# Splitting the query-send semaphore by part, moving part of the key-stack preparation from the Pool engine to the Activation engine, and reordering the SP, Pool, Activation and PE turns

A Trainium2 kernel in raw Bass, reviewed for correctness before it was run.

## The reference

~~~python
import numpy as np
import jax
import jax.numpy as jnp
def _softmax(x, axis=-1):
    return jax.nn.softmax(x, axis=axis)
def _gelu(x):
    return jax.nn.gelu(x, approximate=True)
def _silu(x):
    return jax.nn.silu(x)
def _sigmoid(x):
    return jax.nn.sigmoid(x)
def _layernorm(x, axis=-1, eps=1e-05):
    m = jnp.mean(x, axis=axis, keepdims=True)
    v = jnp.var(x, axis=axis, keepdims=True)
    return (x - m) / jnp.sqrt(v + eps)
def _scatter_add(tgt, idx, src, axis=0):
    return tgt.at[idx].add(src)
def _segment_sum(src, seg, n):
    return jax.ops.segment_sum(src, seg, n)
kernel_name = 'mk_decoder_preln_d1_seqx_r8_87e9a8'
def setup_inputs(seed: int=0):
    np.random.seed(seed)
    _w = jnp.asarray
    def _rec_inputs():
        import jax
        import jax.numpy as jnp
        _rk = jax.random.key(seed)
        x = -0.000125 + 0.9999 * jax.random.normal(jax.random.fold_in(_rk, 1), (8, 128, 512), jnp.float32)
        _lenS = 128 - jax.random.randint(jax.random.fold_in(_rk, 7), (8,), 0, max(1, 128 // 4) + 1, jnp.int32)
        _lenS2 = 128 - jax.random.randint(jax.random.fold_in(_rk, 8), (8,), 0, max(1, 128 // 4) + 1, jnp.int32)
        _ctx_4096P = jax.random.normal(jax.random.fold_in(_rk, 11), (8, 16, 512), jnp.float32)
        _ctx_4096c = jax.random.dirichlet(jax.random.fold_in(_rk, 511), 0.3 * jnp.ones((16,), jnp.float32), (8, 128))
        _ctx_4096t = jnp.einsum('bsk,bkd->bsd', _ctx_4096c, _ctx_4096P)
        _ctx_4096t = _ctx_4096t * jax.lax.rsqrt(jnp.mean(jnp.square(_ctx_4096t)) + 1e-12) * 0.953939
        ctx_4096 = -1.52775e-05 + 0.999936 * (_ctx_4096t + 0.3 * jax.random.normal(jax.random.fold_in(_rk, 611), (8, 128, 512), jnp.float32))
        return (x, ctx_4096)
    x, ctx_4096 = _rec_inputs()
    def _L0_attn_setup():
        import math
        import jax, jax.numpy as jnp
        import numpy as np
        NUM_HEADS = 32
        HIDDEN = 512
        HEAD_DIM = HIDDEN // NUM_HEADS
        NEG_INF = -1e+30
        def _alibi_slopes(n: int) -> jnp.ndarray:
            cp2 = 2 ** math.floor(math.log2(n))
            base = 2.0 ** (-2.0 ** (-(math.log2(cp2) - 3)))
            slopes = base ** np.arange(1, cp2 + 1, dtype=np.float64)
            if cp2 != n:
                extra_base = 2.0 ** (-2.0 ** (-(math.log2(2 * cp2) - 3)))
                rem = min(cp2, n - cp2)
                extra = extra_base ** np.arange(1, 1 + 2 * rem, 2, dtype=np.float64)
                slopes = np.concatenate([slopes, extra])
            return jnp.asarray(slopes, dtype=jnp.float32)
        key = jax.random.key(seed)
        k1, k2, k3 = jax.random.split(key, 3)
        B, S = (2, 256)
        hidden_states = jax.random.normal(k1, (B, S, HIDDEN), dtype=jnp.float32)
        Wqkv = jax.random.normal(k2, (HIDDEN, NUM_HEADS * HEAD_DIM + 2 * HEAD_DIM), dtype=jnp.float32) * 0.02
        Wo = jax.random.normal(k3, (HIDDEN, HIDDEN), dtype=jnp.float32) * 0.02
        return {'hidden_states': hidden_states, 'Wqkv': Wqkv, 'Wo': Wo}
    _L0_attn_all = _L0_attn_setup()
    _L0_attn_in = {k: v for k, v in _L0_attn_all.items() if k in ('Wqkv', 'Wo')}
    del _L0_attn_all
    def _L0_xattn_setup():
        import jax, jax.numpy as jnp
        import numpy as np
        H = 8
        C = 2
        def _autocorrelation(Q, K, V):
            B, L, D = Q.shape
            d = D // H
            q = Q.reshape(B, L, H, d).transpose(0, 2, 1, 3)
            k = K.reshape(B, L, H, d).transpose(0, 2, 1, 3)
            v = V.reshape(B, L, H, d).transpose(0, 2, 1, 3)
            qf = jnp.fft.fft(q, axis=2)
            kf = jnp.fft.fft(k, axis=2)
            corr = jnp.fft.ifft(qf * jnp.conj(kf), axis=2).real
            topk = int(C * np.log(L))
            w, idx = jax.lax.top_k(corr.transpose(0, 1, 3, 2), topk)
            w = jax.nn.softmax(w, axis=-1)
            pos = jnp.arange(L)[:, None]
            out = jnp.zeros_like(v)
            for i in range(topk):
                g = jnp.minimum(idx[:, :, None, :, i] + pos, L - 1)
                out = out + w[:, :, None, :, i] * jnp.take_along_axis(v, g, axis=2)
            return out.transpose(0, 2, 1, 3).reshape(B, L, D)
        key = jax.random.key(seed)
        k1, k2, k3 = jax.random.split(key, 3)
        B, L, D = (16, 64, 512)
        Q = jax.random.normal(k1, (B, L, D), dtype=jnp.float32)
        K = jax.random.normal(k2, (B, L, D), dtype=jnp.float32)
        V = jax.random.normal(k3, (B, L, D), dtype=jnp.float32)
        return {'Q': Q, 'K': K, 'V': V}
    _L0_xattn_all = _L0_xattn_setup()
    _L0_xattn_in = {k: v for k, v in _L0_xattn_all.items() if k in ()}
    del _L0_xattn_all
    def _L0_ffn_setup():
        import jax, jax.numpy as jnp
        import numpy as np
        IN_F = 512
        OUT_F = 512
        RANK = 8
        NUM_EXPERTS = 64
        TOP_K = 16
        ROUTER_DIM = 16
        ALPHA = 32
        SCALING = ALPHA / TOP_K
        BOTTLENECK = NUM_EXPERTS * RANK
        key = jax.random.key(seed)
        ks = jax.random.split(key, 5)
        x = jax.random.normal(ks[0], (4, 512, IN_F), dtype=jnp.float32)
        bound_a = float(np.sqrt(6.0 / IN_F))
        A_w = jax.random.uniform(ks[1], (BOTTLENECK, IN_F), jnp.float32, -bound_a, bound_a)
        B_w = jax.random.normal(ks[2], (OUT_F, BOTTLENECK), dtype=jnp.float32) * 0.02
        Wq_w = jax.random.normal(ks[3], (ROUTER_DIM, IN_F), dtype=jnp.float32) * 0.02
        keys = jax.random.normal(ks[4], (NUM_EXPERTS, ROUTER_DIM), dtype=jnp.float32) * 0.01
        return {'x': x, 'A_w': A_w, 'B_w': B_w, 'Wq_w': Wq_w, 'keys': keys}
    _L0_ffn_all = _L0_ffn_setup()
    _L0_ffn_in = {k: v for k, v in _L0_ffn_all.items() if k in ('A_w', 'B_w', 'Wq_w', 'keys')}
    del _L0_ffn_all
    return {'x': x, 'ctx_4096': ctx_4096, 'L0_attn_Wqkv': _L0_attn_in['Wqkv'], 'L0_attn_Wo': _L0_attn_in['Wo'], 'L0_ffn_A_w': _L0_ffn_in['A_w'], 'L0_ffn_B_w': _L0_ffn_in['B_w'], 'L0_ffn_Wq_w': _L0_ffn_in['Wq_w'], 'L0_ffn_keys': _L0_ffn_in['keys']}
def reference(x, ctx_4096, L0_attn_Wqkv, L0_attn_Wo, L0_ffn_A_w, L0_ffn_B_w, L0_ffn_Wq_w, L0_ffn_keys):
    import jax
    import jax.numpy as jnp
    def _L0_attn_ref(hidden_states, Wqkv, Wo):
        import math
        import jax, jax.numpy as jnp
        import numpy as np
        NUM_HEADS = 32
        HIDDEN = 512
        HEAD_DIM = HIDDEN // NUM_HEADS
        NEG_INF = -1e+30
        def _alibi_slopes(n: int) -> jnp.ndarray:
            cp2 = 2 ** math.floor(math.log2(n))
            base = 2.0 ** (-2.0 ** (-(math.log2(cp2) - 3)))
            slopes = base ** np.arange(1, cp2 + 1, dtype=np.float64)
            if cp2 != n:
                extra_base = 2.0 ** (-2.0 ** (-(math.log2(2 * cp2) - 3)))
                rem = min(cp2, n - cp2)
                extra = extra_base ** np.arange(1, 1 + 2 * rem, 2, dtype=np.float64)
                slopes = np.concatenate([slopes, extra])
            return jnp.asarray(slopes, dtype=jnp.float32)
        B, S, H = hidden_states.shape
        nH, d = (NUM_HEADS, HEAD_DIM)
        scale = d ** (-0.5)
        qkv = hidden_states @ Wqkv
        q = qkv[..., :nH * d].reshape(B, S, nH, d)
        k = qkv[..., nH * d:nH * d + d]
        v = qkv[..., nH * d + d:]
        scores = jnp.einsum('bqhd,bkd->bhqk', q, k) * scale
        pos_q = jnp.arange(S)[:, None]
        pos_k = jnp.arange(S)[None, :]
        slopes = _alibi_slopes(nH)
        alibi = slopes[:, None, None] * (pos_k - pos_q).astype(jnp.float32)
        causal = pos_k <= pos_q
        scores = jnp.where(causal[None, None], scores + alibi[None], NEG_INF)
        probs = jax.nn.softmax(scores, axis=-1)
        attn = jnp.einsum('bhqk,bkd->bqhd', probs, v).reshape(B, S, H)
        return attn @ Wo
    def _L0_xattn_ref(Q, K, V):
        import jax, jax.numpy as jnp
        import numpy as np
        H = 8
        C = 2
        def _autocorrelation(Q, K, V):
            B, L, D = Q.shape
            d = D // H
            q = Q.reshape(B, L, H, d).transpose(0, 2, 1, 3)
            k = K.reshape(B, L, H, d).transpose(0, 2, 1, 3)
            v = V.reshape(B, L, H, d).transpose(0, 2, 1, 3)
            qf = jnp.fft.fft(q, axis=2)
            kf = jnp.fft.fft(k, axis=2)
            corr = jnp.fft.ifft(qf * jnp.conj(kf), axis=2).real
            topk = int(C * np.log(L))
            w, idx = jax.lax.top_k(corr.transpose(0, 1, 3, 2), topk)
            w = jax.nn.softmax(w, axis=-1)
            pos = jnp.arange(L)[:, None]
            out = jnp.zeros_like(v)
            for i in range(topk):
                g = jnp.minimum(idx[:, :, None, :, i] + pos, L - 1)
                out = out + w[:, :, None, :, i] * jnp.take_along_axis(v, g, axis=2)
            return out.transpose(0, 2, 1, 3).reshape(B, L, D)
        return _autocorrelation(Q, K, V)
    def _L0_ffn_ref(x, A_w, B_w, Wq_w, keys):
        import jax, jax.numpy as jnp
        import numpy as np
        IN_F = 512
        OUT_F = 512
        RANK = 8
        NUM_EXPERTS = 64
        TOP_K = 16
        ROUTER_DIM = 16
        ALPHA = 32
        SCALING = ALPHA / TOP_K
        BOTTLENECK = NUM_EXPERTS * RANK
        q = jnp.einsum('bsd,rd->bsr', x, Wq_w)
        scores = jnp.einsum('bsr,er->bse', q, keys)
        top_vals, top_idx = jax.lax.top_k(scores, TOP_K)
        top_w = jax.nn.softmax(top_vals, axis=-1)
        gate = jnp.sum(jax.nn.one_hot(top_idx, NUM_EXPERTS, dtype=top_w.dtype) * top_w[..., None], axis=-2)
        z = jnp.einsum('bsd,nd->bsn', x, A_w)
        z = z.reshape(*z.shape[:-1], NUM_EXPERTS, RANK)
        z_gated = (z * gate[..., None]).reshape(*z.shape[:-2], BOTTLENECK)
        out = jnp.einsum('bsn,on->bso', z_gated, B_w) * SCALING
        return out
    x = x + _L0_attn_ref(_layernorm(x, axis=-1), L0_attn_Wqkv, L0_attn_Wo)
    x = x + _L0_xattn_ref(_layernorm(x, axis=-1), ctx_4096, ctx_4096)
    x = x + _L0_ffn_ref(_layernorm(x, axis=-1), L0_ffn_A_w, L0_ffn_B_w, L0_ffn_Wq_w, L0_ffn_keys)
    return x
_drawn_inputs = setup_inputs
def setup_inputs(seed=0):
    import zlib
    import numpy as np
    out = dict(_drawn_inputs(seed))
    spreads = {}
    factors = {}
    for name, (base, spread) in spreads.items():
        noise = np.random.default_rng([zlib.crc32(name.encode()), seed]).standard_normal(out[name].shape)
        drawn = base * np.exp(spread * noise) if base else spread * noise
        out[name] = jnp.asarray(drawn.astype(out[name].dtype))
    for name, factor in factors.items():
        out[name] = (out[name] * factor).astype(out[name].dtype)
    return out
~~~

## The kernel before

This version passed the check below.

Parts that the change does not touch are left out, as marked.

~~~python
from contextlib import ExitStack
import concourse.bass as bass
from concourse import mybir
F32 = mybir.dt.float32
F32R = mybir.dt.float32r
BF16 = mybir.dt.bfloat16
ALU = mybir.AluOpType
ACT = mybir.ActivationFunctionType
AX = mybir.AxisListType
NB, S, D = 8, 128, 512
NC = D // 128
HEADS, HD = 32, 16
HC = 128 // HD
EXPERTS, RANK, RDIM = 64, 8, 16
TAPS, TOPK = 9, 16
SCALING = 32.0 / TOPK
EPS = 1e-5
LOW = -3.0e38
PICKED = -1.0e38
(FWD, GV, GWD, CR1, CR2, EI1, EI2, OI1, OI2, IDENT) = range(10)
NMATS = 10
BY_QUERY = (0, 1, 2, 0, 1, 3, 2, 0)
BY_KEY = (0, 1, 6)
NCONST = 6
PAIRS = [(0, 0), (0, 1), (0, 2), (1, 0), (1, 1), (2, 0)]
QROWS = len(PAIRS) * HD
KROWS = QROWS + 5
JORDER = [0, 2, 4, 6, 1, 3, 5, 7]
def decoder_layer(nc, x, ctx_in, wqkv, wo, a_t, b_t, wq_t, keys_t, mats, pos, slope, rank_l, rank_r, blockmask, parts, ones_pad, identb, causal, sum_k, sum_v, out):
    st = ExitStack()
    with st:
        def sb(name, shape, dt=F32):
            return st.enter_context(nc.sbuf_tensor(name, shape, dt))
        def pb(name, dt=F32):
            return st.enter_context(nc.psum_tensor(name, [128, 512], dt))
        def sem(name):
            return st.enter_context(nc.semaphore(name))
# ... lines 38 to 97 left out
        po1 = sb("po1", [128, D]); po2 = sb("po2", [128, D])
        stats3 = sb("stats3", [128, 6]); mv3 = sb("mv3", [128, 2]); ve3 = sb("ve3", [128, 1]); rstd3 = sb("rstd3", [128, 1])
        hn = sb("hn", [128, D])
        h_t = sb("h_t", [128, NC, S])
        h_h = [sb(f"h_h{h}", [128, NC, S], F32R) for h in range(2)]
        rq_t = sb("rq_t", [128, S])
        sc = sb("sc", [128, EXPERTS]); sc2 = sb("sc2", [128, EXPERTS]); sc3 = sb("sc3", [128, EXPERTS])
        st8a = sb("st8a", [128, 8]); st8b = sb("st8b", [128, 8]); negs = sb("negs", [128, 1])
        esc = sb("esc", [128, EXPERTS]); gate = sb("gate", [128, EXPERTS]); gsum = sb("gsum", [128, 1]); grec = sb("grec", [128, 1])
        gate2 = sb("gate2", [128, EXPERTS])
        zg = sb("zg", [128, D])
        zg_h = [sb(f"zg_h{h}", [128, NC, S], F32R) for h in range(2)]
        q_dram = nc.dram_tensor("q_parts", (3, 128, NC * S), BF16).ap()
        P = [pb(f"bank{i}") for i in range(8)]
        names = """held in_ident in_rank in_x0 in_x in_ctx in_last in_mat in_wqkv in_wo in_wa in_wb in_wr in_small tab_ready const_ready
            stat1 mvr1 vadd1 rstdr1 xn_ready xnT_ps xnT_ready q_ps qhi_ready q1_ready qf_ready qrest_ready q2_ready q3_ready kv4_ps kv_ps kvt_ready khi_ready kf_ready kstep k_rows2r kstack_ready kb_ready v_ready q_sent q_stacked attn_f attn_hi hT_hi hT_lo zgT_hi wsplit mctx_ready ctx_hi ctx_ready
            ql_ps ql_max maxT_ps nmax_ready rank_ready kl_ps exp_ready pv_ps den_ps rsum_ready attn_ready wo_ps a_done
            stat2 mvr2 vadd2 rstdr2 qn_ready fq_ps fctx_ps fv_ready gv_ready pr_ready corr_ps corr_ready top_a top_b ecorr_ready wtap_step wtap_ready
            wT_ps wT_ready fw_ps pe_ready fwo_ps po_ready inv_ps b_done
            stat3 mvr3 vadd3 rstdr3 hn_ready hT_ps hT_ready z_ps rq_ps rq_ready sc_ps sc_ready top_c esc_ready gate_step zg_ready zgT_ps zgT_ready
            ffn_ps c_done out_done""".split()
        s = {n: sem(n) for n in names}
        def hold(eng, name, value):
            eng.wait_ge(s[name], value)
            if not isinstance(value, int):
                eng.sem_inc(s["held"], 1)
        def freed(eng, name, value, alone=False):
            if not isinstance(value, int) or value > 0:
                if alone:
                    hold(eng, name, value)
                else:
                    eng.wait_ge(s[name], value)
        block = st.enter_context(nc.Block())
        def turns(eng, body):
# ... lines 132 to 139 left out
        def _(sp):
# ... lines 141 to 143 left out
            for dst, src in ((maskt, causal), (positions, pos), (slopes, slope), (bmask, blockmask), (idb, identb), (sel_k, sum_k),
                             (sel_v, sum_v)):
                sp.dma_start(dst[:, :], src).then_inc(s["in_small"], 16)
            sp.dma_start(rank_lhs[:, :], rank_l).then_inc(s["in_rank"], 16)
            sp.dma_start(q_stack[QROWS:QROWS + 3, :, :, :], rank_r).then_inc(s["in_rank"], 16)
            sp.dma_start(part_mask[:, :], parts).then_inc(s["in_rank"], 16)
            sp.dma_start(onesp[:, :, :], ones_pad).then_inc(s["in_rank"], 16)
            sp.dma_start(stage[:, :, :], wo.rearrange("(k p) n -> p k n", p=128)).then_inc(s["in_wo"], 16)
            sp.dma_start(mat[:, 0:IDENT, :], mats[:, 0:IDENT, :]).then_inc(s["in_mat"], 16)
            sp.dma_start(x_all[:, 1:NB, :], x[1:NB].rearrange("b t d -> t b d")).then_inc(s["in_x"], 16)
            sp.wait_ge(s["const_ready"], NCONST)
            sp.dma_start(w_rq[:, :, 0:RDIM], wq_t.rearrange("(k p) n -> p k n", p=128)).then_inc(s["in_wr"], 16)
            for k in range(NC):
                sp.dma_start(w_keys[32 * k:32 * k + RDIM, :], keys_t).then_inc(s["in_wr"], 16)
            def body(a, b, c):
                if a is not None:
                    freed(sp, "ctx_ready", a, alone=True)
                    sp.dma_start(ctx_raw[:, :], ctx_in[bass.ds(a, 1)].rearrange("b t d -> (b t) d")).then_inc(s["in_ctx"], 16)
                    freed(sp, "fv_ready", a * 4, alone=True)
                    sp.dma_start(ctx_last[:, :], ctx_in[bass.ds(a, 1), S - 1, :]).then_inc(s["in_last"], 16)
                    freed(sp, "q_stacked", a * 96, alone=True)
                    for n, ready in enumerate(("q1_ready", "q2_ready", "q3_ready")):
                        hold(sp, ready, a * 2 + 2 if n == 0 else a + 1)
                        sp.dma_start(q_dram[n], q_part[n][:, :]).then_inc(s["q_sent"], 16)
                    freed(sp, "kl_ps", a * 8, alone=True)
                    hold(sp, "q_sent", a * 48 + 48)
                    for n, (qp, _) in enumerate(PAIRS):
                        sp.dma_start(q_stack[n * HD:(n + 1) * HD, :, :, :], q_dram[qp].rearrange("(j d) n -> d j n", d=HD)
                                     ).then_inc(s["q_stacked"], 16)
                    hold(sp, "nmax_ready", a * 2 + 1)
                    sp.dma_start(q_stack[QROWS + 3:QROWS + 4, :, :, :], nm_hi[:, :]).then_inc(s["rank_ready"], 16)
                    hold(sp, "nmax_ready", a * 2 + 2)
                    sp.dma_start(q_stack[QROWS + 4:QROWS + 5, :, :, :], nm_lo[:, :]).then_inc(s["rank_ready"], 16)
                    if isinstance(a, int) and a == 0:
                        sp.wait_ge(s["wsplit"], 2)
                        sp.dma_start(stage[:, :, :], a_t.rearrange("(k p) n -> p k n", p=128)).then_inc(s["in_wa"], 16)
                    if isinstance(a, int) and a == 1:
                        sp.wait_ge(s["wsplit"], 4)
                        sp.dma_start(stage[:, :, :], b_t.rearrange("(k p) n -> p k n", p=128)).then_inc(s["in_wb"], 16)
                if c is not None:
                    hold(sp, "c_done", c + 1)
                    sp.dma_start(out[bass.ds(c, 1)].rearrange("b t d -> (b t) d"), x_all[:, c, :]).then_inc(s["out_done"], 16)
            turns(sp, body)
            sp.wait_ge(s["out_done"], 16 * NB)
        @block.gpsimd
        def _(pool):
# ... lines 190 to 195 left out
            def rstd(n, mvr, vadd, rstdr, mv, ve, rs):
                hold(pool, mvr, n + 1)
                pool.tensor_scalar(ve[:, :], mv[:, 1:2], EPS, None, ALU.add).then_inc(s[vadd], 1)
                pool.wait_ge(s[vadd], n + 1)
                pool.tensor_tensor(rs[:, :], ve[:, :], half_neg[:, :], ALU.pow).then_inc(s[rstdr], 1)
            def split_context(n):
                freed(pool, "fctx_ps", n * 2, alone=True)
                hold(pool, "in_ctx", n * 16 + 16)
                pool.tensor_copy(ctx_h[0][:, :], ctx_raw[:, :]).then_inc(s["ctx_hi"], 1)
                pool.wait_ge(s["ctx_hi"], n + 1)
                pool.tensor_tensor(ctx_h[1][:, :], ctx_raw[:, :], ctx_h[0][:, :].bitcast(F32), ALU.subtract).then_inc(s["ctx_ready"], 1)
            def body(a, b, c):
                if a is not None:
                    pool.wait_ge(s["khi_ready"], a + 1)
                    freed(pool, "ql_ps", a * 8)
                    pool.tensor_tensor(kb_hi[:, :, :], k_hi[:, :].bitcast(F32).rearrange("p (o t) -> p o t", o=1).broadcast_to([128, HC, S]),
                                       bmask[:, :].rearrange("p (j o) -> p j o", o=1).broadcast_to([128, HC, S]),
                                       ALU.mult).then_inc(s["kb_ready"], 1)
                if c is not None:
                    pool.wait_ge(s["hT_ready"], c + 1)
                    freed(pool, "z_ps", c, alone=True)
                    pool.tensor_tensor(h_h[1][:, :, :], h_t[:, :, :], h_h[0][:, :, :].bitcast(F32),
                                       ALU.subtract).then_inc(s["hT_lo"], 1)
                if a is not None:
                    pool.wait_ge(s["q1_ready"], a * 2 + 2)
                    pool.wait_ge(s["qf_ready"], a * 2 + 2)
                    freed(pool, "q3_ready", a)
                    pool.tensor_tensor(q_rest[:, :], q_f[:, :], q_part[0][:, :], ALU.subtract).then_inc(s["qrest_ready"], 1)
                    hold(pool, "qrest_ready", a + 1)
                    freed(pool, "q_sent", a * 48, alone=True)
                    pool.tensor_copy(q_part[1][:, :], q_rest[:, :]).then_inc(s["q2_ready"], 1)
                if b is not None:
                    rstd(b, "mvr2", "vadd2", "rstdr2", mv2, ve2, rstd2)
                if a is not None:
                    pool.wait_ge(s["q2_ready"], a + 1)
                    pool.tensor_tensor(q_part[2][:, :], q_rest[:, :], q_part[1][:, :], ALU.subtract).then_inc(s["q3_ready"], 1)
                if a is not None:
                    hold(pool, "kf_ready", a + 1)
                    pool.tensor_copy(k_part[0][:, :], k_f[:, :]).then_inc(s["kstep"], 1)
                    pool.wait_ge(s["kstep"], a * 8 + 1)
                    pool.tensor_tensor(k_rest[:, :], k_f[:, :], k_part[0][:, :], ALU.subtract).then_inc(s["kstep"], 1)
                    hold(pool, "kstep", a * 8 + 2)
                    pool.tensor_copy(k_part[1][:, :], k_rest[:, :]).then_inc(s["kstep"], 1)
                    pool.wait_ge(s["kstep"], a * 8 + 3)
                    pool.tensor_tensor(k_part[2][:, :], k_rest[:, :], k_part[1][:, :], ALU.subtract).then_inc(s["kstep"], 1)
                    pool.wait_ge(s["kstep"], a * 8 + 4)
                    for n in range(3):
                        pool.tensor_tensor(k_rows[n][:, :], k_part[n][:, :], part_mask[:, n:n + 1].broadcast_to([128, S]),
                                           ALU.mult).then_inc(s["kstep"], 1)
                    pool.wait_ge(s["kstep"], a * 8 + 7)
                    pool.tensor_tensor(k_rows01[:, :], k_rows[0][:, :], k_rows[1][:, :], ALU.add).then_inc(s["kstep"], 1)
                    pool.tensor_tensor(k_rows2r[:, :], k_rows[2][:, :], rank_lhs[:, :], ALU.add).then_inc(s["k_rows2r"], 1)
                    pool.wait_ge(s["kstep"], a * 8 + 8)
                    pool.wait_ge(s["k_rows2r"], a + 1)
                    freed(pool, "kl_ps", a * 8)
                    pool.tensor_tensor(k_stack[:, :], k_rows01[:, :], k_rows2r[:, :], ALU.add).then_inc(s["kstack_ready"], 1)
                if isinstance(a, int) and a == 1:
                    pool.wait_ge(s["wsplit"], 3)
                    pool.tensor_tensor(w_a[1][:, :, :], stage[:, :, :], w_a[0][:, :, :].bitcast(F32), ALU.subtract).then_inc(s["wsplit"], 1)
                if isinstance(a, int) and a == 2:
                    pool.wait_ge(s["wsplit"], 5)
                    pool.tensor_tensor(w_b[1][:, :, :], stage[:, :, :], w_b[0][:, :, :].bitcast(F32), ALU.subtract).then_inc(s["wsplit"], 1)
                if a is not None:
                    rstd(a + 1, "mvr1", "vadd1", "rstdr1", mv1, ve1, rstd1)
                    split_context(a)
                if isinstance(a, int) and a == 0:
                    pool.wait_ge(s["mctx_ready"], 1)
                    pool.tensor_tensor(mctx[1][:, :, :], mat[:, FWD:FWD + 2, :], mctx[0][:, :, :].bitcast(F32), ALU.subtract).then_inc(s["mctx_ready"], 1)
                    pool.wait_ge(s["wsplit"], 1)
                    pool.tensor_tensor(w_o[1][:, :, :], stage[:, :, :], w_o[0][:, :, :].bitcast(F32), ALU.subtract).then_inc(s["wsplit"], 1)
                if b is not None:
                    rstd(b, "mvr3", "vadd3", "rstdr3", mv3, ve3, rstd3)
            pool.wait_ge(s["const_ready"], NCONST)
            rstd(0, "mvr1", "vadd1", "rstdr1", mv1, ve1, rstd1)
            pool.wait_ge(s["in_small"], 16 * 7)
            pool.wait_ge(s["in_rank"], 16 * 4)
            turns(pool, body)
        @block.scalar
        def _(act):
            def copy(dst, src):
                return act.activation(dst, src, ACT.Copy)
            def body(a, b, c):
                if a is not None:
                    act.wait_ge(s["xnT_ps"], a + 1)
                    freed(act, "kv_ps", a)
                    copy(xn_t[:, :, :], P[0][:, :]).then_inc(s["xnT_ready"], 1)
                if b is not None:
                    act.wait_ge(s["fctx_ps"], b * 2 + 1)
                    freed(act, "pe_ready", b)
                    copy(fv[:, :], P[5][:, :]).then_inc(s["fv_ready"], 1)
                if a is not None:
                    act.wait_ge(s["kv4_ps"], a + 1)
                    freed(act, "v_ready", a * 2)
                    copy(kv_t[:, :], P[0][:, 0:S]).then_inc(s["kvt_ready"], 1)
                if b is not None:
                    copy(fvx[0:64, :], P[5][64:128, :]).then_inc(s["fv_ready"], 1)
                    copy(fvx[64:128, :], P[5][0:64, :]).then_inc(s["fv_ready"], 1)
                if a is not None:
                    act.wait_ge(s["kv_ps"], a + 1)
                    copy(k_hi[:, :], P[0][:, S:2 * S]).then_inc(s["khi_ready"], 1)
                    copy(k_f[:, :], P[0][:, S:2 * S]).then_inc(s["kf_ready"], 1)
                if b is not None:
                    act.wait_ge(s["in_last"], b * 16 + 16)
                    act.wait_ge(s["fv_ready"], b * 4 + 3)
                    copy(fvx[0:1, :], ctx_last[:, :]).then_inc(s["fv_ready"], 1)
                    act.wait_ge(s["attn_f"], b + 1)
                    copy(attn_h[0][:, :], rsum[:, :]).then_inc(s["attn_hi"], 1)
                def q_half(half):
                    ch = slice(half * 2 * S, half * 2 * S + 2 * S)
                    act.wait_ge(s["q_ps"], a * 2 + half + 1)
                    act.activation(q_hi[:, 2 * half:2 * half + 2, :], P[1 + half][:, 0:2 * S], ACT.Copy, scale=HD ** -0.5).then_inc(s["qhi_ready"], 1)
                    if half == 0:
                        freed(act, "qrest_ready", a)
                        freed(act, "q_sent", a * 48)
                    act.activation(q_f[:, ch], P[1 + half][:, 0:2 * S], ACT.Copy, scale=HD ** -0.5).then_inc(s["qf_ready"], 1)
                    act.activation(q_part[0][:, ch], P[1 + half][:, 0:2 * S], ACT.Copy, scale=HD ** -0.5).then_inc(s["q1_ready"], 1)
                if a is not None:
                    q_half(0)
                if c is not None:
                    act.wait_ge(s["hT_ps"], c + 1)
                    freed(act, "z_ps", c)
                    copy(h_h[0][:, :, :], P[6][:, :]).then_inc(s["hT_hi"], 1)
                    copy(h_t[:, :, :], P[6][:, :]).then_inc(s["hT_ready"], 1)
                if a is not None:
                    q_half(1)
                if c is not None:
                    act.wait_ge(s["rq_ps"], c + 1)
                    copy(rq_t[:, :], P[6][:, 0:S]).then_inc(s["rq_ready"], 1)
                    act.wait_ge(s["sc_ps"], c + 1)
                    copy(sc[:, :], P[6][:, 128:128 + EXPERTS]).then_inc(s["sc_ready"], 1)
                if isinstance(a, int) and a == 0:
                    act.wait_ge(s["in_wo"], 16)
                    copy(w_o[0][:, :, :], stage[:, :, :]).then_inc(s["wsplit"], 1)
                    act.wait_ge(s["in_mat"], 16)
                    copy(mctx[0][:, :, :], mat[:, FWD:FWD + 2, :]).then_inc(s["mctx_ready"], 1)
                if isinstance(a, int) and a == 1:
                    act.wait_ge(s["in_wa"], 16)
                    copy(w_a[0][:, :, :], stage[:, :, :]).then_inc(s["wsplit"], 1)
                if c is not None:
                    act.wait_ge(s["top_c"], c * 6 + 2)
                    act.activation(esc[:, :], sc[:, :], ACT.Exp, bias=negs[:, :]).then_inc(s["esc_ready"], 1)
                if c is not None:
                    act.wait_ge(s["zgT_ps"], c + 1)
                    copy(zg_h[0][:, :, :], P[6][:, :]).then_inc(s["zgT_hi"], 1)
                if b is not None:
                    freed(act, "po_ready", b)
                    act.wait_ge(s["fctx_ps"], b * 2 + 2)
                    copy(gv[:, :], P[5][:, :]).then_inc(s["gv_ready"], 1)
                    copy(gvx[0:64, :], P[5][64:128, :]).then_inc(s["gv_ready"], 1)
                    copy(gvx[64:128, :], P[5][0:64, :]).then_inc(s["gv_ready"], 1)
                if b is not None:
                    act.wait_ge(s["corr_ps"], b + 1)
                    freed(act, "wtap_step", b * 3)
                    copy(corr[:, :, :], P[4][:, :]).then_inc(s["corr_ready"], 1)
                if b is not None:
                    act.wait_ge(s["top_a"], b * 5 + 5)
# ... lines 352 to 360 left out
                if b is not None:
                    act.wait_ge(s["wT_ps"], b + 1)
                    copy(wtap_t[:, :], P[4][:, :]).then_inc(s["wT_ready"], 1)
                if isinstance(a, int) and a == 1:
                    act.wait_ge(s["in_wb"], 16)
                    copy(w_b[0][:, :, :], stage[:, :, :]).then_inc(s["wsplit"], 1)
            turns(act, body)
        @block.vector
        def _(dve):
            def moments(n, src, stats, mv, stat, mvr):
                dve.bn_stats(stats[:, :], src).then_inc(s[stat], 1)
                hold(dve, stat, n + 1)
                dve.bn_aggr(mv[:, :], stats[:, :]).then_inc(s[mvr], 1)
            def normalize(n, dst, src, mv, rs, rstdr, ready):
                dve.wait_ge(s[rstdr], n + 1)
                dve.tensor_scalar(dst, src, mv[:, 0:1], rs[:, 0:1], ALU.subtract, ALU.mult).then_inc(s[ready], 1)
            def row_max(a, n):
                dve.wait_ge(s["ql_ps"], a * 8 + n + 1)
# ... lines 379 to 387 left out
            def router_gates(c):
# ... lines 389 to 394 left out
                dve.wait_ge(s["top_c"], c * 6 + 6)
                dve.tensor_reduce(gsum[:, :], gate[:, :], AX.X, ALU.add).then_inc(s["gate_step"], 1)
                dve.wait_ge(s["gate_step"], c * 3 + 1)
                dve.reciprocal(grec[:, :], gsum[:, :]).then_inc(s["gate_step"], 1)
# ... lines 399 to 406 left out
            def delays(b):
# ... lines 408 to 426 left out
                dve.wait_ge(s["wtap_step"], b * 3 + 1)
                dve.tensor_reduce(wsum[:, :], wtap[:, :, :], AX.X, ALU.add).then_inc(s["wtap_step"], 1)
                dve.wait_ge(s["wtap_step"], b * 3 + 2)
                dve.reciprocal(wrec[:, :], wsum[:, :]).then_inc(s["wtap_step"], 1)
# ... lines 431 to 433 left out
            def body(a, b, c):
                if a is not None:
                    dve.wait_ge(s["kf_ready"], a + 1)
                    for par in range(2):
                        dve.tensor_copy(vpad[:, par, HD * par:HD * par + HD], P[0][:, 2 * S:2 * S + HD]).then_inc(s["v_ready"], 1)
                if a is not None:
                    for n in range(3):
# ... lines 441 to 445 left out
                if b is not None:
                    dve.wait_ge(s["wo_ps"], b + 1)
                    dve.tensor_tensor(x_all[:, b, :], x_all[:, b, :], P[3][:, :], ALU.add).then_inc(s["a_done"], 1)
                    hold(dve, "a_done", b + 1)
                    moments(b, x_all[:, b, :], stats2, mv2, "stat2", "mvr2")
# ... lines 451 to 464 left out
                if a is not None:
# ... lines 466 to 469 left out
                    dve.scalar_tensor_tensor(out=nm_lo[:, :], in0=P[2][0:HEADS, 0:S], scalar=-1.0, in1=nm_hi[:, :],
                                             op0=ALU.mult, op1=ALU.subtract).then_inc(s["nmax_ready"], 1)
                if c is not None:
                    dve.wait_ge(s["zgT_hi"], c + 1)
                    dve.tensor_tensor(zg_h[1][:, :, :], P[6][:, :].rearrange("p (c t) -> p c t", c=NC), zg_h[0][:, :, :].bitcast(F32),
                                      ALU.subtract).then_inc(s["zgT_ready"], 1)
                if a is not None:
                    if isinstance(a, int) and a == 0:
# ... lines 478 to 481 left out
                if a is not None:
                    dve.wait_ge(s["xnT_ps"], a + 1)
                    normalize(a + 1, xn[:, :], x_all[:, a + 1, :], mv1, rstd1, "rstdr1", "xn_ready")
                if c is not None:
                    dve.wait_ge(s["ffn_ps"], c + 1)
                    dve.tensor_tensor(x_all[:, c, :], x_all[:, c, :], P[7][:, :], ALU.add).then_inc(s["c_done"], 1)
                if b is not None:
                    dve.wait_ge(s["fw_ps"], b + 1)
                    dve.tensor_tensor(pr1[:, :], P[4][:, :], fv[:, :], ALU.mult)
                    dve.tensor_tensor(pr2[:, :], P[4][:, :], fvx[:, :], ALU.mult).then_inc(s["pe_ready"], 1)
                    dve.wait_ge(s["fwo_ps"], b + 1)
                    dve.wait_ge(s["gv_ready"], b * 3 + 3)
# ... lines 494 to 499 left out
                if b is not None:
                    dve.wait_ge(s["inv_ps"], b + 1)
                    dve.tensor_tensor(x_all[:, b, :], x_all[:, b, :], P[4][:, :], ALU.add).then_inc(s["b_done"], 1)
                if b is not None:
                    hold(dve, "b_done", b + 1)
                    moments(b, x_all[:, b, :], stats3, mv3, "stat3", "mvr3")
                if a is not None:
                    dve.wait_ge(s["pv_ps"], a + 1)
                    dve.wait_ge(s["rsum_ready"], a + 1)
                    dve.tensor_tensor(rsum[:, :], P[2][:, :], rsum[:, :], ALU.mult).then_inc(s["attn_f"], 1)
                if b is not None:
                    freed(dve, "hT_ps", b)
                    normalize(b, hn[:, :], x_all[:, b, :], mv3, rstd3, "rstdr3", "hn_ready")
                if a is not None:
                    dve.wait_ge(s["attn_hi"], a + 1)
                    dve.tensor_tensor(attn_h[1][:, :], rsum[:, :], attn_h[0][:, :].bitcast(F32), ALU.subtract).then_inc(s["attn_ready"], 1)
            dve.wait_ge(s["in_x0"], 16)
            moments(0, x_all[:, 0, :], stats1, mv1, "stat1", "mvr1")
# ... lines 518 to 520 left out
            for h in range(HEADS):
                dve.scalar_tensor_tensor(out=tab[:, h // HC, h % HC, :], in0=positions[:, :], scalar=slopes[:, h:h + 1], in1=maskt[:, :],
                                         op0=ALU.mult, op1=ALU.add).then_inc(s["tab_ready"], 1)
            turns(dve, body)
        @block.tensor
        def _(pe):
# ... lines 527 to 535 left out
            def context(b, n):
                if n:
                    pe.wait_ge(s["fv_ready"], b * 4 + 4)
                else:
                    freed(pe, "po_ready", b)
                halves(P[5][:, :], [m[:, n, :] for m in mctx], [r[:, :] for r in ctx_h], True, True).then_inc(s["fctx_ps"], 1)
            def scores_by_query(a, n):
                if n == 0:
                    pe.wait_ge(s["kb_ready"], a + 1)
                    pe.wait_ge(s["qhi_ready"], a * 2 + 1)
                    pe.wait_ge(s["v_ready"], a * 2 + 2)
                if n == 1:
                    pe.wait_ge(s["q1_ready"], a * 2 + 1)
                if n == 2:
                    pe.wait_ge(s["q1_ready"], a * 2 + 2)
                if n in (3, 4):
                    pe.wait_ge(s["ql_max"], a * 8 + n - 2)
# ... lines 553 to 555 left out
                pe.matmul(P[BY_QUERY[n]][:, :], q_hi[:, ch, :], kb_hi[:, 4 * hf:4 * hf + 4, :], start=True, stop=False)
                pe.matmul(P[BY_QUERY[n]][:, :], idb[:, :], tab[:, ch, 4 * hf:4 * hf + 4, :], start=False, stop=True).then_inc(s["ql_ps"], 1)
            def scores_by_key(a, n):
                j = JORDER[n]
                if n == 0:
                    pe.wait_ge(s["kstack_ready"], a + 1)
                    pe.wait_ge(s["q_stacked"], a * 96 + 96)
                    pe.wait_ge(s["rank_ready"], a * 32 + 32)
                if n >= 3:
                    pe.wait_ge(s["exp_ready"], a * 8 + n - 2)
                pe.matmul(P[BY_KEY[n % 3]][:, :], maskt[:, :], idb[:, :].rearrange("p (o t) -> p o t", o=1).broadcast_to([128, NC, S]),
                          start=True, stop=False)
                pe.matmul(P[BY_KEY[n % 3]][:, :], k_stack[0:KROWS, :], q_stack[:, j, :, :], start=False, stop=True).then_inc(s["kl_ps"], 1)
            def body(a, b, c):
                first = isinstance(a, int) and a == 0
                if a is not None:
                    pe.wait_ge(s["xn_ready"], a + 1)
                    freed(pe, "exp_ready", a * 8)
                    transposes(0, xn[:, :], "xnT_ps")
                if isinstance(b, int) and b == 0:
                    pe.wait_ge(s["in_mat"], 16)
                    pe.wait_ge(s["mctx_ready"], 2)
                if b is not None:
                    pe.wait_ge(s["ctx_ready"], b + 1)
                    context(b, 0)
                if a is not None:
                    if first:
                        pe.wait_ge(s["in_wqkv"], 16)
                    pe.wait_ge(s["xnT_ready"], a + 1)
                    for k in range(NC):
                        last = pe.matmul(P[0][32 * k:32 * k + 32, 0:S], w_qkv[:, k, HEADS * HD:], xn_t[:, k, :], start=True, stop=True)
                    last.then_inc(s["kv4_ps"], 1)
                for n in range(NC):
                    if a is not None:
                        for k in range(NC):
                            last = pe.matmul(P[1 + n // 2][:, n % 2 * S:n % 2 * S + S], w_qkv[:, k, n * 128:(n + 1) * 128], xn_t[:, k, :],
                                             start=(k == 0), stop=(k == NC - 1))
                        if n % 2:
                            last.then_inc(s["q_ps"], 1)
                        if n == 1 and not first:
                            pe.wait_ge(s["attn_f"], a)
                        if n == 0:
                            if first:
                                pe.wait_ge(s["in_small"], 16 * 7)
                            pe.wait_ge(s["kvt_ready"], a + 1)
                            pe.matmul(P[0][:, S:2 * S], sel_k[:, :], kv_t[:, :], start=True, stop=True)
                            pe.matmul(P[0][:, 2 * S:2 * S + HD], kv_t[:, :], sel_v[:, :], start=True, stop=True).then_inc(s["kv_ps"], 1)
                    if c is not None and n == 2:
                        if isinstance(c, int) and c == 0:
                            pe.wait_ge(s["in_wr"], 16 * (NC + 1))
                        pe.wait_ge(s["hn_ready"], c + 1)
                        freed(pe, "zgT_ready", c)
                        transposes(6, hn[:, :], "hT_ps")
                if first:
                    pe.wait_ge(s["in_small"], 16 * 7)
                    pe.wait_ge(s["tab_ready"], HEADS)
                if a is not None:
                    scores_by_query(a, 0)
                    scores_by_query(a, 1)
                if c is not None:
                    pe.wait_ge(s["hT_ready"], c + 1)
                    for k in range(NC):
                        last = pe.matmul(P[6][32 * k:32 * k + 32, 0:S], w_rq[:, k, :], h_t[:, k, :], start=True, stop=True)
# ... lines 619 to 621 left out
                if b is not None:
                    pe.wait_ge(s["attn_ready"], b + 1)
                    if isinstance(b, int) and b == 0:
                        pe.wait_ge(s["wsplit"], 2)
                for k in range(NC):
                    if b is not None:
# ... lines 628 to 630 left out
                    if c is not None and k == 0:
                        pe.wait_ge(s["rq_ready"], c + 1)
                        pe.matmul(P[6][:, 128:128 + EXPERTS], rq_t[:, :], w_keys[:, :], start=True, stop=True).then_inc(s["sc_ps"], 1)
                    if a is not None and k == 1:
                        scores_by_query(a, 3)
                if c is not None:
                    freed(pe, "c_done", c)
                    pe.wait_ge(s["hT_lo"], c + 1)
                    if isinstance(c, int) and c == 0:
                        pe.wait_ge(s["wsplit"], 4)
                for k in range(NC):
                    if a is not None and k < 3:
# ... lines 643 to 651 left out
                if b is not None:
                    pe.wait_ge(s["qn_ready"], b + 1)
                    freed(pe, "b_done", b)
                    pe.matmul(P[4][:, :], mat[:, FWD, :], qn[:, :], start=True, stop=True).then_inc(s["fq_ps"], 1)
                if c is not None:
                    pe.wait_ge(s["zg_ready"], c + 1)
# ... lines 658 to 669 left out
                if c is not None:
                    pe.wait_ge(s["zgT_ready"], c + 1)
                    if isinstance(c, int) and c == 0:
                        pe.wait_ge(s["wsplit"], 6)
                    for k in range(NC):
                        last = halves(P[7][:, :], [m[:, k, :] for m in zg_h], [w[:, k, :] for w in w_b], k == 0, k == NC - 1)
# ... lines 676 to 698 left out
                if b is not None:
                    pe.wait_ge(s["wT_ready"], b + 1)
                    pe.matmul(P[4][:, :], mat[:, FWD, :], wtap_t[:, :], start=True, stop=True).then_inc(s["fw_ps"], 1)
                    pe.wait_ge(s["gv_ready"], b * 3 + 3)
                    pe.matmul(P[5][:, :], mat[:, GWD, :], wtap_t[:, :], start=True, stop=True).then_inc(s["fwo_ps"], 1)
                if a is not None:
                    values(1, 2, vpad).then_inc(s["pv_ps"], 1)
                if b is not None:
                    pe.wait_ge(s["pe_ready"], b + 1)
                    pe.matmul(P[4][:, :], mat[:, EI1, :], pr1[:, :], start=True, stop=False)
                    pe.matmul(P[4][:, :], mat[:, EI2, :], pr2[:, :], start=False, stop=False)
                    pe.wait_ge(s["po_ready"], b + 1)
                    pe.matmul(P[4][:, :], mat[:, OI1, :], po1[:, :], start=False, stop=False)
                    pe.matmul(P[4][:, :], mat[:, OI2, :], po2[:, :], start=False, stop=True).then_inc(s["inv_ps"], 1)
            pe.wait_ge(s["in_ident"], 16)
            turns(pe, body)
def _constants():
# ... lines 716 to 764 left out
    return {"mats": mats, "pos": np.tile(pos.astype(np.float32), (128, 1)), "slope": np.tile(slopes, (128, 1)), "rank_l": rank_l, "rank_r": rank_r, "blockmask": blockmask, "parts": parts, "ones_pad": ones_pad,
            "identb": np.eye(128).astype(bf), "causal": np.where(pos[None, :] > pos[:, None], np.float32(-1e30), np.float32(0)).astype(bf),
            "sum_k": sum_k, "sum_v": sum_v}
def kernel(x, ctx_4096, L0_attn_Wqkv, L0_attn_Wo, L0_ffn_A_w, L0_ffn_B_w, L0_ffn_Wq_w, L0_ffn_keys):
# ... lines 769 to 778 left out
    args = [nc.dram_tensor(n, v.shape, mybir.dt.from_np(v.dtype), kind="ExternalInput").ap() for n, v in arrays.items()]
    out = nc.dram_tensor("out", (NB, S, D), F32, kind="ExternalOutput").ap()
# ... lines 781 to 784 left out
~~~

## The change

The change shortens the path to the by-key scores. Each of the three bf16 query parts gets its own `q_sent` semaphore, so a part can be restacked from DRAM as soon as it has landed. The first key part and its masked rows move from Pool to the Activation engine, which can produce both straight from `k_f`. The Activation and PE turns are reordered so that key evacuation and the `hn` transposes come earlier and the less urgent `fvx` copies come later.

~~~diff
--- before.py
+++ after.py
@@ -109,9 +109,9 @@
         zg_h = [sb(f"zg_h{h}", [128, NC, S], F32R) for h in range(2)]
         q_dram = nc.dram_tensor("q_parts", (3, 128, NC * S), BF16).ap()
         P = [pb(f"bank{i}") for i in range(8)]
         names = """held in_ident in_rank in_x0 in_x in_ctx in_last in_mat in_wqkv in_wo in_wa in_wb in_wr in_small tab_ready const_ready
-            stat1 mvr1 vadd1 rstdr1 xn_ready xnT_ps xnT_ready q_ps qhi_ready q1_ready qf_ready qrest_ready q2_ready q3_ready kv4_ps kv_ps kvt_ready khi_ready kf_ready kstep k_rows2r kstack_ready kb_ready v_ready q_sent q_stacked attn_f attn_hi hT_hi hT_lo zgT_hi wsplit mctx_ready ctx_hi ctx_ready
+            stat1 mvr1 vadd1 rstdr1 xn_ready xnT_ps xnT_ready q_ps qhi_ready q1_ready qf_ready qrest_ready q2_ready q3_ready kv4_ps kv_ps kvt_ready khi_ready kf_ready kstep k1_ready krows_ready kstack_ready kb_ready v_ready q_sent0 q_sent1 q_sent2 q_stacked attn_f attn_hi hT_hi hT_lo zgT_hi wsplit mctx_ready ctx_hi ctx_ready
             ql_ps ql_max maxT_ps nmax_ready rank_ready kl_ps exp_ready pv_ps den_ps rsum_ready attn_ready wo_ps a_done
             stat2 mvr2 vadd2 rstdr2 qn_ready fq_ps fctx_ps fv_ready gv_ready pr_ready corr_ps corr_ready top_a top_b ecorr_ready wtap_step wtap_ready
             wT_ps wT_ready fw_ps pe_ready fwo_ps po_ready inv_ps b_done
             stat3 mvr3 vadd3 rstdr3 hn_ready hT_ps hT_ready z_ps rq_ps rq_ready sc_ps sc_ready top_c esc_ready gate_step zg_ready zgT_ps zgT_ready
@@ -161,16 +161,24 @@
                     sp.dma_start(ctx_raw[:, :], ctx_in[bass.ds(a, 1)].rearrange("b t d -> (b t) d")).then_inc(s["in_ctx"], 16)
                     freed(sp, "fv_ready", a * 4, alone=True)
                     sp.dma_start(ctx_last[:, :], ctx_in[bass.ds(a, 1), S - 1, :]).then_inc(s["in_last"], 16)
                     freed(sp, "q_stacked", a * 96, alone=True)
-                    for n, ready in enumerate(("q1_ready", "q2_ready", "q3_ready")):
-                        hold(sp, ready, a * 2 + 2 if n == 0 else a + 1)
-                        sp.dma_start(q_dram[n], q_part[n][:, :]).then_inc(s["q_sent"], 16)
+                    def send(n, ready, value):
+                        hold(sp, ready, value)
+                        sp.dma_start(q_dram[n], q_part[n][:, :]).then_inc(s[f"q_sent{n}"], 16)
+                    def stack(n):
+                        hold(sp, f"q_sent{n}", a * 16 + 16)
+                        for row, (qp, _) in enumerate(PAIRS):
+                            if qp == n:
+                                sp.dma_start(q_stack[row * HD:(row + 1) * HD, :, :, :], q_dram[n].rearrange("(j d) n -> d j n", d=HD)
+                                             ).then_inc(s["q_stacked"], 16)
+                    send(0, "q1_ready", a * 2 + 2)
+                    send(1, "q2_ready", a + 1)
                     freed(sp, "kl_ps", a * 8, alone=True)
-                    hold(sp, "q_sent", a * 48 + 48)
-                    for n, (qp, _) in enumerate(PAIRS):
-                        sp.dma_start(q_stack[n * HD:(n + 1) * HD, :, :, :], q_dram[qp].rearrange("(j d) n -> d j n", d=HD)
-                                     ).then_inc(s["q_stacked"], 16)
+                    stack(0)
+                    send(2, "q3_ready", a + 1)
+                    stack(1)
+                    stack(2)
                     hold(sp, "nmax_ready", a * 2 + 1)
                     sp.dma_start(q_stack[QROWS + 3:QROWS + 4, :, :, :], nm_hi[:, :]).then_inc(s["rank_ready"], 16)
                     hold(sp, "nmax_ready", a * 2 + 2)
                     sp.dma_start(q_stack[QROWS + 4:QROWS + 5, :, :, :], nm_lo[:, :]).then_inc(s["rank_ready"], 16)
@@ -221,33 +229,31 @@
                     pool.wait_ge(s["qf_ready"], a * 2 + 2)
                     freed(pool, "q3_ready", a)
                     pool.tensor_tensor(q_rest[:, :], q_f[:, :], q_part[0][:, :], ALU.subtract).then_inc(s["qrest_ready"], 1)
                     hold(pool, "qrest_ready", a + 1)
-                    freed(pool, "q_sent", a * 48, alone=True)
+                    freed(pool, "q_sent1", a * 16, alone=True)
                     pool.tensor_copy(q_part[1][:, :], q_rest[:, :]).then_inc(s["q2_ready"], 1)
+                    pool.wait_ge(s["q2_ready"], a + 1)
+                    freed(pool, "q_sent2", a * 16)
+                    pool.tensor_tensor(q_part[2][:, :], q_rest[:, :], q_part[1][:, :], ALU.subtract).then_inc(s["q3_ready"], 1)
                 if b is not None:
                     rstd(b, "mvr2", "vadd2", "rstdr2", mv2, ve2, rstd2)
                 if a is not None:
-                    pool.wait_ge(s["q2_ready"], a + 1)
-                    pool.tensor_tensor(q_part[2][:, :], q_rest[:, :], q_part[1][:, :], ALU.subtract).then_inc(s["q3_ready"], 1)
-                if a is not None:
-                    hold(pool, "kf_ready", a + 1)
-                    pool.tensor_copy(k_part[0][:, :], k_f[:, :]).then_inc(s["kstep"], 1)
-                    pool.wait_ge(s["kstep"], a * 8 + 1)
+                    pool.wait_ge(s["k1_ready"], a + 1)
                     pool.tensor_tensor(k_rest[:, :], k_f[:, :], k_part[0][:, :], ALU.subtract).then_inc(s["kstep"], 1)
-                    hold(pool, "kstep", a * 8 + 2)
+                    hold(pool, "kstep", a * 7 + 1)
                     pool.tensor_copy(k_part[1][:, :], k_rest[:, :]).then_inc(s["kstep"], 1)
-                    pool.wait_ge(s["kstep"], a * 8 + 3)
+                    pool.wait_ge(s["kstep"], a * 7 + 2)
                     pool.tensor_tensor(k_part[2][:, :], k_rest[:, :], k_part[1][:, :], ALU.subtract).then_inc(s["kstep"], 1)
-                    pool.wait_ge(s["kstep"], a * 8 + 4)
-                    for n in range(3):
+                    pool.wait_ge(s["kstep"], a * 7 + 3)
+                    for n in (1, 2):
                         pool.tensor_tensor(k_rows[n][:, :], k_part[n][:, :], part_mask[:, n:n + 1].broadcast_to([128, S]),
                                            ALU.mult).then_inc(s["kstep"], 1)
-                    pool.wait_ge(s["kstep"], a * 8 + 7)
+                    pool.wait_ge(s["kstep"], a * 7 + 5)
+                    pool.wait_ge(s["krows_ready"], a + 1)
                     pool.tensor_tensor(k_rows01[:, :], k_rows[0][:, :], k_rows[1][:, :], ALU.add).then_inc(s["kstep"], 1)
-                    pool.tensor_tensor(k_rows2r[:, :], k_rows[2][:, :], rank_lhs[:, :], ALU.add).then_inc(s["k_rows2r"], 1)
-                    pool.wait_ge(s["kstep"], a * 8 + 8)
-                    pool.wait_ge(s["k_rows2r"], a + 1)
+                    pool.tensor_tensor(k_rows2r[:, :], k_rows[2][:, :], rank_lhs[:, :], ALU.add).then_inc(s["kstep"], 1)
+                    pool.wait_ge(s["kstep"], a * 7 + 7)
                     freed(pool, "kl_ps", a * 8)
                     pool.tensor_tensor(k_stack[:, :], k_rows01[:, :], k_rows2r[:, :], ALU.add).then_inc(s["kstack_ready"], 1)
                 if isinstance(a, int) and a == 1:
                     pool.wait_ge(s["wsplit"], 3)
@@ -278,52 +284,58 @@
                 if a is not None:
                     act.wait_ge(s["xnT_ps"], a + 1)
                     freed(act, "kv_ps", a)
                     copy(xn_t[:, :, :], P[0][:, :]).then_inc(s["xnT_ready"], 1)
+                if a is not None:
+                    act.wait_ge(s["kv4_ps"], a + 1)
+                    freed(act, "v_ready", a * 2)
+                    copy(kv_t[:, :], P[0][:, 0:S]).then_inc(s["kvt_ready"], 1)
+                if a is not None:
+                    act.wait_ge(s["kv_ps"], a + 1)
+                    copy(k_hi[:, :], P[0][:, S:2 * S]).then_inc(s["khi_ready"], 1)
+                    copy(k_f[:, :], P[0][:, S:2 * S]).then_inc(s["kf_ready"], 1)
                 if b is not None:
                     act.wait_ge(s["fctx_ps"], b * 2 + 1)
                     freed(act, "pe_ready", b)
                     copy(fv[:, :], P[5][:, :]).then_inc(s["fv_ready"], 1)
-                if a is not None:
-                    act.wait_ge(s["kv4_ps"], a + 1)
-                    freed(act, "v_ready", a * 2)
-                    copy(kv_t[:, :], P[0][:, 0:S]).then_inc(s["kvt_ready"], 1)
-                if b is not None:
-                    copy(fvx[0:64, :], P[5][64:128, :]).then_inc(s["fv_ready"], 1)
-                    copy(fvx[64:128, :], P[5][0:64, :]).then_inc(s["fv_ready"], 1)
-                if a is not None:
-                    act.wait_ge(s["kv_ps"], a + 1)
-                    copy(k_hi[:, :], P[0][:, S:2 * S]).then_inc(s["khi_ready"], 1)
-                    copy(k_f[:, :], P[0][:, S:2 * S]).then_inc(s["kf_ready"], 1)
-                if b is not None:
-                    act.wait_ge(s["in_last"], b * 16 + 16)
-                    act.wait_ge(s["fv_ready"], b * 4 + 3)
-                    copy(fvx[0:1, :], ctx_last[:, :]).then_inc(s["fv_ready"], 1)
                     act.wait_ge(s["attn_f"], b + 1)
                     copy(attn_h[0][:, :], rsum[:, :]).then_inc(s["attn_hi"], 1)
                 def q_half(half):
                     ch = slice(half * 2 * S, half * 2 * S + 2 * S)
                     act.wait_ge(s["q_ps"], a * 2 + half + 1)
                     act.activation(q_hi[:, 2 * half:2 * half + 2, :], P[1 + half][:, 0:2 * S], ACT.Copy, scale=HD ** -0.5).then_inc(s["qhi_ready"], 1)
                     if half == 0:
                         freed(act, "qrest_ready", a)
-                        freed(act, "q_sent", a * 48)
+                        freed(act, "q_sent0", a * 16)
                     act.activation(q_f[:, ch], P[1 + half][:, 0:2 * S], ACT.Copy, scale=HD ** -0.5).then_inc(s["qf_ready"], 1)
                     act.activation(q_part[0][:, ch], P[1 + half][:, 0:2 * S], ACT.Copy, scale=HD ** -0.5).then_inc(s["q1_ready"], 1)
-                if a is not None:
-                    q_half(0)
                 if c is not None:
                     act.wait_ge(s["hT_ps"], c + 1)
                     freed(act, "z_ps", c)
                     copy(h_h[0][:, :, :], P[6][:, :]).then_inc(s["hT_hi"], 1)
                     copy(h_t[:, :, :], P[6][:, :]).then_inc(s["hT_ready"], 1)
                 if a is not None:
+                    q_half(0)
+                if a is not None:
                     q_half(1)
                 if c is not None:
                     act.wait_ge(s["rq_ps"], c + 1)
                     copy(rq_t[:, :], P[6][:, 0:S]).then_inc(s["rq_ready"], 1)
+                if b is not None:
+                    copy(fvx[0:64, :], P[5][64:128, :]).then_inc(s["fv_ready"], 1)
+                    copy(fvx[64:128, :], P[5][0:64, :]).then_inc(s["fv_ready"], 1)
+                if c is not None:
                     act.wait_ge(s["sc_ps"], c + 1)
                     copy(sc[:, :], P[6][:, 128:128 + EXPERTS]).then_inc(s["sc_ready"], 1)
+                if b is not None:
+                    act.wait_ge(s["in_last"], b * 16 + 16)
+                    act.wait_ge(s["fv_ready"], b * 4 + 3)
+                    copy(fvx[0:1, :], ctx_last[:, :]).then_inc(s["fv_ready"], 1)
+                if a is not None:
+                    act.wait_ge(s["kf_ready"], a + 1)
+                    freed(act, "kstack_ready", a)
+                    copy(k_part[0][:, :], k_f[:, :]).then_inc(s["k1_ready"], 1)
+                    act.activation(k_rows[0][:, :], k_f[:, :], ACT.Copy, scale=part_mask[:, 0:1]).then_inc(s["krows_ready"], 1)
                 if isinstance(a, int) and a == 0:
                     act.wait_ge(s["in_wo"], 16)
                     copy(w_o[0][:, :, :], stage[:, :, :]).then_inc(s["wsplit"], 1)
                     act.wait_ge(s["in_mat"], 16)
@@ -599,9 +611,9 @@
                                 pe.wait_ge(s["in_small"], 16 * 7)
                             pe.wait_ge(s["kvt_ready"], a + 1)
                             pe.matmul(P[0][:, S:2 * S], sel_k[:, :], kv_t[:, :], start=True, stop=True)
                             pe.matmul(P[0][:, 2 * S:2 * S + HD], kv_t[:, :], sel_v[:, :], start=True, stop=True).then_inc(s["kv_ps"], 1)
-                    if c is not None and n == 2:
+                    if c is not None and n == 1:
                         if isinstance(c, int) and c == 0:
                             pe.wait_ge(s["in_wr"], 16 * (NC + 1))
                         pe.wait_ge(s["hn_ready"], c + 1)
                         freed(pe, "zgT_ready", c)
~~~

## The check

The check is the build for the chip, then a run in the instruction-level simulator with its race detector on. The run must end, and the outputs must be finite and agree with the reference within bounds. The ways it can end:

A. it passes
B. a data race: two accesses to the same memory (SBUF, PSUM or DRAM) that nothing orders, a PSUM bank conflict among them
C. a semaphore race: a wait that different increments can meet, or an increment or clear that is not ordered with a wait and can change what the wait sees
D. deadlock or hang: instructions wait on each other for ever, whether the build finds the cycle, the simulator stops, or the run times out
E. NaN or inf turns up in an output or on the way
F. wrong values: finite, but they differ from the reference by more than the check allows
G. a read of memory that was never written or still holds another tile's data, or an access out of bounds
H. the build refuses the kernel: no space, an operand or instruction that the hardware rules do not allow, or a check of the builder such as low-precision accumulation
I. the chip stops the program with an error

## The review, before the run

**Inputs of the moved key work (least trusted).** The new Activation instruction is `act.activation(k_rows[0][:, :], k_f[:, :], ACT.Copy, scale=part_mask[:, 0:1])`. `part_mask` is written by an SP DMA that signals `in_rank`. Until now only Pool read it, and Pool runs `pool.wait_ge(s["in_rank"], 16 * 4)` before its turns. The Activation block shows no wait on `in_rank`, and none is added.

A transitive order would have to come from what Activation waits on in turn 0, where `b` and `c` are None.
- The waits are `xnT_ps`>=1, `kv4_ps`>=1, `kv_ps`>=1, `q_ps`>=1 and 2, and `kf_ready`>=1.
- `freed` skips integer zero, so `qrest_ready`, `q_sent0` and `kstack_ready` give nothing.
- Behind those, PE has waited on `in_ident`, `xn_ready`, `in_wqkv`, `xnT_ready`, `in_small` and `kvt_ready`.
- `xn_ready` goes back through DVE to Pool's `rstd(0, ...)`, which Pool runs before its `in_rank` wait.
- PE's first wait on Pool's turn work is `kb_ready`, in `scores_by_query(a, 0)`, after both `q_ps` increments.

So no visible line orders the `part_mask` DMA before this read. `in_small` does not help: it counts seven other DMAs, and the Trainium skill's DMA page says completion is not FIFO per issuing engine. In time the small load has very likely landed, so values would be right, but a detector that follows semaphores sees an unordered write and read. Later turns are covered, because PE has by then waited on `kstack_ready`.

**Query parts.** Each `q_sentN` gets one 16 per trip and is awaited at `a * 16 + 16`.
- - Reuse is guarded part by part: `q_part[0]` by `q_sent0` and `qrest_ready`, `q_part[1]` by `q_sent1` and `q3_ready`, `q_part[2]` by `q_sent2`.
- `q_dram` is rewritten only after `q_stacked` reaches `a * 96`.
- `PAIRS` gives 3, 2 and 1 stack DMAs for parts 0, 1 and 2, still 96 per trip.
- `q_stack` is still behind `kl_ps` at `a * 8`. Safe.

**Key counts.** `kstep` now rises by 7: `k_rest` 1, `k_part[1]` 2, `k_part[2]` 3, rows 1 and 2 to 5, the two sums to 7. The waits are 1, 2, 3, 5 and 7. `krows_ready` covers row 0, and `k1_ready` also carries `k_f`, because Activation waits on `kf_ready` first. Overwriting `k_part[0]` and `k_rows[0]` waits for `kstack_ready` at `a`, after Pool's last reads. Safe.

**Numerics.** With a 0/1 mask, scaling `k_f` and then rounding equals masking the rounded part. The remaining doubt is whether the unseen dtype of `part_mask` suits a scale pointer.

**Deadlock.** Activation now waits for `attn_f` at `b + 1` after the key copies. DVE gives that in the previous turn before its own `attn_hi` wait, and what the key copies need from DVE in that turn, `xn_ready` among it, also comes before that wait. `sc_ps` needs `attn_ready`, `rq_ready` and scores 0 to 2, all fed by earlier Activation steps. The `fvx` row now follows `sc_ps`. This would cycle only if PE ran `context(b, 1)` before the router scores matmul. The three omitted lines after the `rq` loop have room for its increment and `scores_by_query(a, 2)`, so the second context belongs later. SP's wait on `fv_ready` at `a * 4` needs only prior-trip SP work.

**PSUM.** Bank 6 transposes at `n == 1` still wait for `zgT_ready` at `c`. Bank 5 is held until `fv_ready` reaches `b * 4 + 4`, so the late `fvx` copies are protected. Banks 0 to 2 keep their `v_ready` and `q1_ready` guards.

Chances: A 12%, B 76%, C 2%, D 3%, E 1%, F 1%, G 2%, H 3%, I 0%.

Forecast: B.

## The result

The version failed with a data race.

~~~text
RaceCondition: Single-core race (core 0)
READ(part_mask) without proper synchronization with prior op WRITE(part_mask) that updates in_rank to 48, but this READ only waited on in_rank >= 0. The prior op is SDMA packets on HWDGE queue of SP (qSPDynamicHW) engines 0,1,2,3,4,5,6,7,8,9,10,11,12,13,14,15 (#12 on engine 0).
Prior Instruction I-64 :  SP DMACopy out=[dt.float32@part_mask_set:[[3, 128], [1, 3]]] in=[dt.float32@in_parts_set:[[3, 128], [1, 3]]] queue=qSPDynamicHW mode=Copy oob_is_err=True cce_op=AluOpType.bypass single_packet=False ant_dge_precooked=True  update:S[in_rank]+=16
Current Instruction I-521 : ACT Activation out=[dt.bfloat16@k_rows0_set:[[128, 128], [1, 128]]] in=[dt.float32@k_f_set:[[128, 128], [1, 128]], 0, dt.float32@part_mask_set:[[3, 128], [1, 1]], 0] func=ActivationFunctionType.Copy  update:S[krows_ready]++1
~~~

## The repair

A later version passed the same check. Against the failing version:

~~~diff
--- before.py
+++ after.py
@@ -326,18 +326,20 @@
                 if c is not None:
                     act.wait_ge(s["sc_ps"], c + 1)
                     copy(sc[:, :], P[6][:, 128:128 + EXPERTS]).then_inc(s["sc_ready"], 1)
                 if b is not None:
                     act.wait_ge(s["in_last"], b * 16 + 16)
                     act.wait_ge(s["fv_ready"], b * 4 + 3)
                     copy(fvx[0:1, :], ctx_last[:, :]).then_inc(s["fv_ready"], 1)
                 if a is not None:
                     act.wait_ge(s["kf_ready"], a + 1)
+                    if isinstance(a, int) and a == 0:
+                        act.wait_ge(s["in_rank"], 16 * 4)
                     freed(act, "kstack_ready", a)
                     copy(k_part[0][:, :], k_f[:, :]).then_inc(s["k1_ready"], 1)
                     act.activation(k_rows[0][:, :], k_f[:, :], ACT.Copy, scale=part_mask[:, 0:1]).then_inc(s["krows_ready"], 1)
                 if isinstance(a, int) and a == 0:
                     act.wait_ge(s["in_wo"], 16)
                     copy(w_o[0][:, :, :], stage[:, :, :]).then_inc(s["wsplit"], 1)
                     act.wait_ge(s["in_mat"], 16)
                     copy(mctx[0][:, :, :], mat[:, FWD:FWD + 2, :]).then_inc(s["mctx_ready"], 1)
                 if isinstance(a, int) and a == 1:
~~~

## Why

**The fault.** The change adds an instruction on the Activation engine that reads `part_mask`:

`act.activation(k_rows[0][:, :], k_f[:, :], ACT.Copy, scale=part_mask[:, 0:1]).then_inc(s["krows_ready"], 1)`

`part_mask` is filled by SP with `sp.dma_start(part_mask[:, :], parts).then_inc(s["in_rank"], 16)`. In issue order this is the third of the four loads on `in_rank`, after `rank_lhs` and the `rank_r` rows. The count is therefore 16 + 16 + 16 = 48, which is the "updates in_rank to 48" of the message. The named output, `k_rows0_set`, and operand, `part_mask_set`, identify the reader as this one line.

**Why nothing ordered the two before.** In the passing version the multiply by `part_mask[:, n:n + 1]` ran on Pool for all three rows. Pool executes `pool.wait_ge(s["in_rank"], 16 * 4)` before `turns(pool, body)`, so every Pool read was covered. The change moved row 0 to Activation and left the wait behind on Pool. No printed line of Activation waits on `in_rank`, in accord with the message's "only waited on in_rank >= 0".

**Why no indirect order helps at `a` = 0.** The read waits for `kf_ready`, which Activation raises itself after `kv_ps`. Activation also waits for `xnT_ps`, `kv4_ps` and `q_ps`, all from PE.

PE reaches those through `xn_ready`, which rests on Pool's `rstd(0, ...)`. That call stands before Pool's `in_rank` wait, so it carries no knowledge of the load. The first Pool signal after that wait to reach PE is `kb_ready`, in `scores_by_query(a, 0)`, which comes after both `q_ps` increments.

The nearby guard `freed(act, "kstack_ready", a)` would carry the order, because Pool raises `kstack_ready` after its wait. But `freed` emits nothing for an integer 0. From `a` = 1 on, the guard demands at least 1 and the read is covered. The hole is the first trip only.

**The repair.** The two added lines are:

`if isinstance(a, int) and a == 0:`
`act.wait_ge(s["in_rank"], 16 * 4)`

They stand before the read in Activation's program order, so the read cannot start until all four loads have signalled in full. This is a cure: the wait is the missing dependency itself. Waiting once is enough, since `part_mask` is loaded once and every later Activation read follows that wait.

The value is 64 because four loads share the semaphore. A smaller count could be made up of increments from different loads, so 48 would not prove that the third had landed.

The repaired version keeps everything else and passed. The split `q_sent` semaphores, the new `kstep` counts, the Activation reordering and the PE move to `n == 1` thus needed no change.

**Not settled.** The tool stopped at the unordered read. Whether the values would have been wrong in that run, or how far ahead of the read the load had landed, is not shown.

## On a chip

The hazard is real on a chip: if the load were late, Activation would scale `k_f` by whatever SBUF held, and the by-key scores of the first trip could be wrong. The Trainium skill's DMA page supports this, giving the completion semaphore as the ordering that a kernel has for a DMA. The load is small and issued early, so a wrong result may be rare; how often it would occur was not run.

## The review in hindsight

The review was right in letter and cause. The deciding step was to ask of the moved instruction which operands had changed engine, and to find that the DMA that writes `part_mask` "signals `in_rank`" while the Activation block "shows no wait on `in_rank`". It then listed Activation's waits in turn 0 and followed them back, noticing that Pool's `rstd(0, ...)` runs before Pool's wait and that `kb_ready` comes too late.

One small point: for later turns it credits PE's wait on `kstack_ready`. The shorter proof is `freed(act, "kstack_ready", a)`, two instructions ahead of the read, which also shows why trip 0 alone is open.

Its doubt over the dtype of `part_mask` is closed by the message, which lists it as float32, and by the repaired version, which passed with that operand.

## What to carry to other kernels

When an instruction moves to another engine, list every operand, constants included, and find the wait on the new engine that covers each one; a wait on the old engine does not move with it. Count the first trip separately, because reuse guards that are skipped at zero may be what provides the order in the later trips. If several DMAs in flight together share a semaphore, wait for the full count of every DMA that may have signalled it by then, finished ones included, not for the position of the one that is needed.
